# A change to a kernel

A Trainium2 kernel in raw Bass. Each change is traced through the code before it is run; then its result is given, and at the end why.

## The kernel

This version passes the check below. Parts that the changes do not touch are left out, as marked.

~~~python
from contextlib import ExitStack
import concourse.bass as bass
from concourse import mybir
F32 = mybir.dt.float32
BF16 = mybir.dt.bfloat16
U32 = mybir.dt.uint32
I32 = mybir.dt.int32
ALU = mybir.AluOpType
ACT = mybir.ActivationFunctionType
AX = mybir.AxisListType.X
P = 128
B, SEQ, D = 8, 256, 256
TILES = B * SEQ // P
SPARE = 4
KC = D // P
CTX = 77
H, HD, PAD = 16, 16, 32
# ... lines 18 to 22 left out
E_ROUTED, E_ALL, EH = 8, 10, 128
# ... lines 24 to 29 left out
PACKS = {
# ... lines 31 to 45 left out
ROWS = {
# ... lines 47 to 51 left out
    "L2_ffn": [], "L3_attn": [],
    "L3_xattn": [],
    "L3_ffn": [],
}
# ... lines 56 to 61 stand in the diff
        ("L2_ffn_gx", KC), ("L2_ffn_gs", KC), ("L3_attn_ba", KC), ("L3_attn_bb", KC), ("L3_attn_bc", KC),
        ("L3_attn_g", KC), ("L3_attn_be", KC), ("L3_attn_h0", KC), ("L3_ffn_cb1", KC), ("L3_ffn_cb2", 1),
        ("L3_ffn_cb3", 1), ("L3_ffn_gb1", 1), ("L3_ffn_gb2", 1), ("sign", 1), ("mean", 1), ("one", 1), ("halves", 2),
        ("L3_xattn_bf", 1)]
# ... lines 66 to 68 left out
def Bag(**things):
    return type("Bag", (), things)
def places(fields):
    at, out = 0, {}
    for name, n in fields:
        out[name] = (at, n)
        at += n
    return out, at
COMMON = ("done", "dve_step", "z", "zT_ps", "zT", "qkv_ps", "q", "kv", "s_ps", "s_sb", "prob", "probT_ps", "probT_a",
          "probT_v", "o_ps", "raw", "back_ps", "o", "oT_ps", "oT", "out_ps", "ctx")
class SignalPool:
    def __init__(self, nc, ctx):
        self.nc, self.ctx, self.sems, self.raised, self.own = nc, ctx, {}, {}, {}
# ... lines 82 to 88 stand in the diff
    def lanes(self, name, n):
# ... lines 90 to 94 left out
class Signals:
    def __init__(self, pool, stage, trips, lanes, ahead=(), **per):
        self.stage, self.trips, self.lanes, self.per = stage, trips, lanes, per
        at = {n: pool.called(stage, n) for n in per}
        self.sems = {n: pool.lanes(at[n], lanes) for n in per}
        self.before = [(sem, value) for n in ("done", "zT") if n in pool.sems
                       for sem, value in zip(pool.sems[n], pool.raised[n]) if value]
        self.base = {n: list(pool.raised[at[n]]) for n in per}
        for n, k in per.items():
            for lane in range(lanes):
                pool.raised[at[n]][lane] += trips * k + (n in ahead)
        self.ends = [pool.raised["done"][lane] for lane in (0, 1)]
    def up(self, name, lane=0):
        return self.sems[name][lane], 1
    def at(self, name, lane, trip, n):
        k = self.per[name]
        assert n <= k, (self.stage, name, n, k)
        return self.sems[name][lane], trip * k + (self.base[name][lane] + n)
class Chain:
    def __init__(self, eng, sig, lane, trip, name="dve_step"):
        self.eng, self.sig, self.lane, self.trip, self.name, self.n = eng, sig, lane, trip, name, 0
    def link(self, ins):
        self.n += 1
        ins.then_inc(*self.sig.up(self.name, self.lane))
        self.eng.wait_ge(*self.sig.at(self.name, self.lane, self.trip, self.n))
    def close(self):
        assert self.n == self.sig.per[self.name], (self.sig.stage, self.n)
# ... lines 122 to 124 left out
class Carve:
    def __init__(self, tensor, size, at=0):
        self.tensor, self.size, self.at = tensor, size, at
    def take(self, *shape, dt=None):
        n = 1
        for s in shape:
            n *= s
        words = n if dt is None else (n + 1) // 2
        ap = self.tensor[:, self.at:self.at + words]
        self.at += words
        assert self.at <= self.size, (self.at, self.size)
        if dt is not None:
            ap = ap.bitcast(dt)
        if len(shape) == 2:
            ap = ap.rearrange("p (a b) -> p a b", a=shape[0])
        if len(shape) == 3:
            ap = ap.rearrange("p (a b c) -> p a b c", a=shape[0], b=shape[1])
        return ap
def enter(k, eng, sig):
    for sem, value in sig.before:
        eng.wait_ge(sem, value)
    sem, value = k.loaded[sig.stage]
    if value:
        eng.wait_ge(sem, value)
# ... lines 149 to 156 left out
def w_of(k, stage, name, rows=None):
    at, n = k.pack[stage][name]
# ... lines 159 to 161 left out
    at, n = k.rows[stage][name]
    return k.rowslot[stage][0:1, at:at + n]
def spread_of(k, stage, name):
    at, n = k.spread[stage][name]
    return k.slot[stage][:, at:at + n]
def col_of(k, name, c=0, parts=P):
    at, _ = k.colpos[name]
    return k.cols[0:parts, at + c:at + c + 1]
def scalar_of(k, name, parts=P):
# ... lines 171 to 173 left out
    at, n = k.maskpos[name]
# ... lines 175 to 180 left out
    for _ in range(3):
# ... lines 182 to 187 left out
        ins = v.bn_stats(st[:, 6 * t:6 * t + 6], src[:, t, :])
# ... lines 189 to 191 left out
        ins = v.bn_aggr(st[:, 12 + 2 * t:14 + 2 * t], st[:, 6 * t:6 * t + 6])
# ... lines 193 to 196 left out
        ins = v.tensor_scalar(dst[:, t, :], src[:, t, :], st[:, 12 + 2 * t:13 + 2 * t], st[:, 18 + t:19 + t],
                              ALU.subtract, ALU.mult)
    return ins
def norms_plan(k, stage, split=0):
    earlier = STAGES[STAGES.index(stage) - 1]
    fresh = 0 if earlier in k.stats_ready else {"L0_attn": TILES, "L3_attn": 2}.get(stage, 4)
    return Bag(sig=Signals(k.signals, stage, 1, 1, dve_step=2 + (fresh > 0) + RSQRT_STEPS,
                           **({"n_step": 2 + RSQRT_STEPS} if split else {})),
               fresh=fresh, ready=k.stats_ready.get(earlier), split=split)
def stats_vector(k, dve, sig, lane, trip, lanes=2):
# ... lines 207 to 211 left out
def norms_vector(k, dve, s):
    v = k.nc.vector
    ch = Chain(dve, s.sig, 0, 0)
    hold(k, dve, "vector")
    of = lambda t: k.stats[:, 6 * (SPARE + t):6 * (SPARE + t + 1)]
    for t in range(TILES - s.fresh, TILES):
        ins = v.bn_stats(of(t), k.xs[:, SPARE + t, :])
    if s.fresh:
        ch.link(ins)
    else:
        dve.wait_ge(*s.ready)
    hold(k, dve, "vector")
    for t in range(TILES):
        ins = v.bn_aggr(k.norm[:, t, :], of(t))
    ch.link(ins)
    ch.link(v.tensor_scalar(k.var, k.norm[:, 0:TILES, 1:2].rearrange("p t o -> p (t o)"), LN_EPS, None, ALU.add))
    rsqrt(k, ch.link, k.rstd[:, 0:TILES], k.var, k.newton)
    ch.close()
def norms_part_vector(k, dve, s, part):
    v = k.nc.vector
    first, last = (0, s.split) if part == 0 else (s.split, TILES)
    ch = Chain(dve, s.sig, 0, 0, "n_step" if part else "dve_step")
    sem, value = s.ready
    dve.wait_ge(sem, value - (TILES - last) // 2)
    hold(k, dve, "vector")
    for t in range(first, last):
        ins = v.bn_aggr(k.norm[:, t, :], k.stats[:, 6 * (SPARE + t):6 * (SPARE + t + 1)])
    ch.link(ins)
    var = k.var[:, first:last]
    ch.link(v.tensor_scalar(var, k.norm[:, first:last, 1:2].rearrange("p t o -> p (t o)"), LN_EPS, None, ALU.add))
    rsqrt(k, ch.link, k.rstd[:, first:last], var, k.newton[:, first:last])
    ch.close()
def ln_apply(k, trip, lane, lanes, dst):
    x, tiles = x_of(k, trip, lane, lanes), bass.ts(trip * lanes + lane, 2)
    norm, rstd = k.norm[:, tiles, :], k.rstd[:, tiles]
    for t in (0, 1):
        ins = k.nc.vector.tensor_scalar(dst[:, t, :], x[:, t, :], norm[:, t, 0:1], rstd[:, t:t + 1], ALU.subtract,
                                        ALU.mult)
# ... lines 250 to 263 left out
        ins = k.nc.tensor.matmul(out, lhsT, rhs, start=start and i == 0, stop=i == n - 1)
    if row is not None:
        ins = k.nc.tensor.matmul(out, k.ones[0:1, 0:out.shape[0]], row, start=False, stop=True)
# ... lines 267 to 269 left out
def proj_token(k, out, src, t, w, row=None, kc=KC):
    return products(k, out, [(src[:, c, t:t + P], w[:, c, :]) for c in range(kc)], row)
def zT_tensor(k, pe, sig, trip, bufs, at=1):
# ... lines 273 to 275 left out
def zT_scalar(k, act, sig, trip, bufs, at=1):
# ... lines 277 to 280 left out
def lane_buffers(k, lanes=2):
    c = Carve(k.arena, k.arena_size)
    bufs = []
    for _ in range(lanes):
# ... lines 285 to 291 stand in the diff
               vw=PAD if wide else VW, scale=1.0 / 16.0 if wide else 0.25)
def step(a, n, at):
    return Bag(a=a, n=n, at=at % 2)
def narrow_signals(a):
    per = dict(kv_ps=1, kv=1, q_ps=1, q=1, s_ps=a.rounds, top=a.rounds, part=4, mT_ps=1, mT=1, t_ps=a.rounds,
               prob=a.rounds, o_ps=2, raw=2, back_ps=1, rec=1, o=1)
    if a.causal:
        per.update(z=1, zT_ps=1, zT=1, k_ps=1, k=1)
    return {a.p + name: n for name, n in per.items()}
def narrow_buffers(c, st, causal, zs=1, door=None):
    keys = 2 * (SEQ if causal else CTX)
    return Bag(stage=st, z=[(door or c).take(2, D) for _ in range(zs)], zT=c.take(KC, SEQ), qT=[c.take(KC, SEQ) for _ in (0, 1)],
               kT=[c.take(KC, keys) for _ in (0, 1)], v=[c.take(1 + causal, H, VW) for _ in (0, 1)],
               m=c.take(2, 4, 4), rest=c.take(2, 4, 4), parts=c.take(2, 4, PAD, dt=BF16), mT=c.take(SEQ, dt=BF16),
               gap=c.take(0 if door is None else 1280), prob=c.take(4, 4 * SEQ), prob1=c.take(4, 512 * causal), raw=c.take(4, SEQ), rec=c.take(2, H),
# ... lines 307 to 309 left out
def after(eng, s, u, name, i=1):
    if u is not None:
        eng.wait_ge(*s.sig.at(u.a.p + name, 0, u.n, i))
# ... lines 313 to 318 left out
def pair_scores_tensor(k, pe, s, u, before, r):
    qT, kT = s.qT[u.at], s.kT[u.at] if u.a.wide else keys_of(s, u)
# ... lines 321 to 355 left out
    src = k.ps[:, HI:HI + 4, :]
    if not u.a.causal:
        out, src = s.m[:, r], src[:, :, 0:4 * CTX].rearrange("p i (j f) -> p i j f", j=4)
    elif r == 0:
        out, src = s.m[:, 0], src.rearrange("p i (j f) -> p i j f", j=4)
    else:
        out, src = s.m[:, 1, :, 2 * r - 2:2 * r], src.rearrange("p i (j f) -> p i j f", j=2)
# ... lines 363 to 367 left out
    done = s.sig.up(u.a.p + "part")
# ... lines 369 to 376 left out
def turn_tops_tensor(k, pe, s, u, b, at=0):
# ... lines 378 to 380 left out
        ins = k.nc.tensor.transpose(out[:, t * P:(t + 1) * P], s.parts[:, t].rearrange("p i r -> p (i r)"),
                                    k.identb[:, :])
    ins.then_inc(*s.sig.up(u.a.p + "mT_ps"))
def turn_tops_scalar(k, act, s, u, b, at=0):
    after(act, s, u, "mT_ps")
    k.nc.scalar.activation(s.mT, k.ps[:, b, at:at + P].bitcast(BF16), ACT.Copy).then_inc(*s.sig.up(u.a.p + "mT"))
def turned_pair(k, s, u, c, q, keys, at, fresh):
    n = q.stop - q.start
    for ab in (0, 1):
# ... lines 390 to 393 left out
        if u.a.wide:
            kT, qT = s.kT[u.at][:, j, keys], s.qT[u.at][:, j, q]
        else:
            kT, qT = cut(keys_of(s, u)[:, c, :], half=2)[:, ab, keys], s.qT[u.at][:, c, q]
# ... lines 398 to 401 left out
def turned_scores_tensor(k, pe, s, u, r):
# ... lines 403 to 406 left out
    every, later, first, second = slice(0, SEQ), slice(P, SEQ), slice(0, P), slice(P, SEQ)
    if not u.a.causal:
        ins = turned_pair(k, s, u, r, every, slice(0, CTX), 0, True)
# ... lines 410 to 417 left out
        ins = turned_pair(k, s, u, r - 1, every, first, 0, False)
# ... lines 419 to 434 left out
        at = j % 2 * SEQ
# ... lines 436 to 464 left out
def turn_tensor(k, src, out):
    for c in range(KC):
        for t in (0, 1):
            ins = k.nc.tensor.transpose(out[:, (2 * c + t) * P:(2 * c + t + 1) * P], src[:, t, c * P:(c + 1) * P],
                                        k.ident[:, :])
    return ins
# ... lines 471 to 497 left out
        ins = proj_feature(k, k.ps[:, b, c * SEQ:(c + 1) * SEQ], w_of(k, s.stage, "wk" + u.a.w, KC), s.zT, c * P, P)
# ... lines 499 to 506 left out
        ins = proj_token(k, k.ps[:, b, t * D:(t + 1) * D], s.zT, t * P, w_of(k, s.stage, "wv" + u.a.w, KC))
# ... lines 508 to 515 left out
        ins = proj_feature(k, k.ps[:, b, c * SEQ:(c + 1) * SEQ], w_of(k, s.stage, "wq" + u.a.w, KC), src, c * P, P)
# ... lines 517 to 520 left out
        ins = k.nc.scalar.activation(s.qT[u.at][:, c, :], k.ps[:, b, c * SEQ:(c + 1) * SEQ], ACT.Identity,
                                     bias=col_of(k, f"{s.stage}_bq{u.a.w}", c))
    ins.then_inc(*s.sig.up(u.a.p + "q"))
def turned_z_tensor(k, pe, s, u, b):
    after(pe, s, u, "z")
    turn_tensor(k, s.z[u.n % len(s.z)], k.ps[:, b, :]).then_inc(*s.sig.up(u.a.p + "zT_ps"))
def turned_z_scalar(k, act, s, u, b):
    after(act, s, u, "zT_ps")
    k.nc.scalar.activation(flat(s.zT), k.ps[:, b, :], ACT.Copy).then_inc(*s.sig.up(u.a.p + "zT"))
def turned_z_vector(k, dve, s, u, before):
    after(dve, s, before, "zT_ps")
    hold(k, dve, "vector")
    for t in (2 * u.n, 2 * u.n + 1):
        ins = k.nc.vector.tensor_scalar(s.z[u.n % len(s.z)][:, t % 2, :], k.xs[:, SPARE + t, :], k.norm[:, t, 0:1],
                                        k.rstd[:, t:t + 1], ALU.subtract, ALU.mult)
    ins.then_inc(*s.sig.up(u.a.p + "z"))
def token_out_tensor(k, s, src, w, b, kc=KC):
    for t in (0, 1):
        ins = proj_token(k, k.ps[:, b, t * D:(t + 1) * D], src, t * P, w, None, kc)
# ... lines 540 to 544 left out
        ins = k.nc.vector.bn_stats(k.stats[:, 6 * (SPARE + t):6 * (SPARE + t + 1)], k.xs[:, SPARE + t, :])
# ... lines 546 to 563 left out
    at = lambda i: steps[i] if 0 <= i < len(steps) else None
# ... lines 565 to 568 left out
    s.oT, s.norms = c.take(KC, SEQ), norms_plan(k, st, READY)
    a = narrow("", False)
    s.steps = [step(a, n, n) for n in range(B)]
    s.sig = Signals(k.signals, st, B, 1, z=1, zT_ps=1, zT=1, oT_ps=1, oT=1, out_ps=1, biased=1, done=1, stats=1,
                    **narrow_signals(a))
# ... lines 574 to 577 left out
        now, last, older, soon, _ = neighbours(s.steps, p)
# ... lines 579 to 623 left out
        now, last, _, soon, _ = neighbours(s.steps, p)
# ... lines 625 to 646 left out
        now, last, _, soon, later = neighbours(s.steps, p)
# ... lines 648 to 709 left out
    return Bag(st=c.take(2, 6), mv=c.take(2, 2), var=c.take(2), rstd=c.take(2), t=c.take(2), z=c.take(2, D),
               zb=c.take(KC, SEQ, dt=BF16), u=c.take(KC * SEQ), power=c.take(KC * SEQ), near=c.take(KC * SEQ),
               q=c.take(KC, SEQ, dt=BF16), y=c.take(2, D, dt=BF16), kernel=c.take(KC, D, dt=BF16), scale=c.take(1),
               **{n: c.take(2) for n in ("r", "rh", "rl", "sh", "sl", "e", "part", "r1", "r2")})
# ... lines 714 to 744 left out
        ins = proj_token(k, k.ps[:, 2, t * D:(t + 1) * D], s.f.q, t * P, s.f.kernel)
# ... lines 746 to 758 left out
    v.tensor_tensor(x, x, f.y, ALU.add).then_inc(*s.sig.up("done"))
# ... lines 760 to 1600 left out
GROUPS = NH1 // 4
# ... lines 1602 to 1604 left out
LAG, PROBS = 3, 5
# ... lines 1606 to 1969 left out
SC = SLOTS // P
# ... lines 1971 to 2615 left out
def slots_plan(k):
# ... lines 2617 to 2631 left out
    sig = Signals(k.signals, "L2_ffn", B, 1, z=1, zT_ps=1, zT=1, early_lT_ps=1, ex=1, l=1, l_ps=1, cmax=1, comb=1,
# ... lines 2633 to 2635 left out
                  g_step=34, done=1, stats=1)
# ... lines 2637 to 2708 left out
def processed_tensor(k, pe, s, e, half, first, last):
    w2 = w_of(k, "L2_ffn", "w2", E_SLOT_HID // P)
    if first == 0:
# ... lines 2712 to 2714 left out
        elif e:
            pe.wait_ge(*s.sig.at("slotted", 0, e - 1, 1))
# ... lines 2717 to 2770 left out
def combine_turn_tensor(k, pe, s, f):
    pe.wait_ge(*s.sig.at("slots", 0, f, 1))
    comb = s.buf.l.rearrange("p (t n) -> p t n", t=2)
    for n in range(SC):
        for t in (0, 1):
# ... lines 2776 to 2784 stand in the diff
    return ins
def scan_ab_tensor(k, pe, s, n):
# ... lines 2787 to 2810 stand in the diff
        if f:
# ... lines 2812 to 2822 left out
        if n is not None:
            scan_c_tensor(k, pe, s, n)
        if e is not None:
# ... lines 2826 to 2831 stand in the diff
        if f is not None:
            dispatch_turn_tensor(k, pe, s, f)
        if e is not None:
# ... lines 2835 to 2842 stand in the diff
            combine_turn_tensor(k, pe, s, f)
# ... lines 2844 to 2850 left out
        k.nc.scalar.activation(s.buf.hT[:, j, :], k.ps[:, 4 + j % 2, :], ACT.Gelu).then_inc(*s.sig.up("hid"))
# ... lines 2852 to 2858 stand in the diff
    for c in range(KC):
        ins = k.nc.scalar.activation(dst[:, c, :], k.ps[:, b, c * SEQ:(c + 1) * SEQ], fn, bias=col_of(k, bias, c))
    return ins
def scan_ab_scalar(k, act, s, n):
# ... lines 2863 to 2878 stand in the diff
        if f:
# ... lines 2880 to 2885 left out
        if f is not None:
            act.wait_ge(*sig.at("l", 0, f, 1))
            for i in range(SC):
                ins = a(buf.ex[:, i, :], buf.l[:, i * SEQ:(i + 1) * SEQ], ACT.Exp,
                        bias=buf.m[:, i:i + 1], accum_out=buf.m[:, SC + i:SC + i + 1])
# ... lines 2891 to 2893 left out
        if f is not None:
            act.wait_ge(*sig.at("cmax", 0, f, 1))
            comb = buf.l.rearrange("p (t n) -> p t n", t=2)
            for t in (0, 1):
# ... lines 2898 to 2903 stand in the diff
            act.wait_ge(*sig.at("dispT_ps", 0, f, 1))
# ... lines 2905 to 2910 stand in the diff
                ins = a(buf.slotsT[:, c, :], flat(k.ps[:, 2 * c:2 * c + 2, :]), ACT.Copy,
                        scale=col_of(k, "L2_ffn_gx", c))
# ... lines 2913 to 2917 left out
def processed_vector(k, dve, s, e, half):
    dve.wait_ge(*s.sig.at("proc_ps", 0, e, half + 1))
# ... lines 2920 to 2932 stand in the diff
        ch.link(ins)
# ... lines 2934 to 2940 left out
        for t in (0, 1):
# ... lines 2942 to 2948 stand in the diff
        dve.wait_ge(*s.sig.at("g_a", 0, n, 1))
        for c in range(KC):
            ins = v.tensor_tensor_scan(g.prod[:, c, :], g.a[:, c, :], g.ones, 1.0, ALU.mult, ALU.mult)
        ch.link(ins)
        ch.link(v.tensor_scalar(flat(g.a), flat(g.prod), 1e-8, None, ALU.add))
        ch.link(v.reciprocal(flat(g.a), flat(g.a)))
    else:
        dve.wait_ge(*s.sig.at("g_b", 0, n, 1))
        ch.link(v.tensor_tensor(flat(g.a), flat(g.b), flat(g.a), ALU.mult))
        for c in range(KC):
            ins = v.tensor_tensor_scan(g.sum[:, c, :], g.a[:, c, :], g.ones, 0.0, ALU.add, ALU.mult)
        ch.link(ins)
        for c in range(KC):
            ins = v.scalar_tensor_tensor(g.b[:, c, :], g.sum[:, c, :], col_of(k, "L3_attn_h0", c), g.prod[:, c, :],
                                         ALU.add, ALU.mult)
        ch.link(ins)
        dve.wait_ge(*s.sig.at("g_c", 0, n, 1))
        v.tensor_tensor(flat(g.b), flat(g.b), flat(g.c), ALU.mult).then_inc(*s.sig.up("g_o"))
# ... lines 2967 to 2973 stand in the diff
def L2_ffn_vector(k, dve, s):
# ... lines 2975 to 2981 stand in the diff
        elif f is not None:
            ch = Chain(dve, sig, 0, f)
# ... lines 2984 to 2986 left out
            rms_vector(k, ch, buf.z, buf.zn, buf.sq, buf.norm, 2).then_inc(*sig.up("z"))
# ... lines 2988 to 2993 stand in the diff
            v.tensor_reduce(buf.m[:, 0:SC], logits.rearrange("p b (c t) -> p (b c) t", c=2), AX, ALU.max, negate=True)
# ... lines 2995 to 3006 left out
        if n is not None:
            scan_sums_vector(k, dve, s, n, scan, 0)
        if f is not None:
            dve.wait_ge(*sig.at("dispT_ps", 0, f, 1))
# ... lines 3011 to 3016 stand in the diff
            scan_done_vector(k, dve, s, n, scan)
        if e is not None:
# ... lines 3019 to 3024 left out
            ins.then_inc(*sig.up("slotted"))
        if f is not None:
            dve.wait_ge(*sig.at("combT_ps", 0, f, 1))
            if e is not None:
                dve.wait_ge(*sig.at("slotted", 0, e, 1))
            v.tensor_copy(flat(buf.combT[:, SC // 2:SC, :]), flat(k.ps[:, 2:4, :])).then_inc(*sig.up("combT_v"))
            ch.link(v.reciprocal(buf.rec, buf.m[:, 2 * SC + 2:2 * SC + 4]))
            ch.close()
FW = 2 * HD
# ... lines 3034 to 3050 stand in the diff
    ctxT, wf = k.ctxT[:, :, u.n * CTX:(u.n + 1) * CTX], w_of(k, s.stage, "wf", 4)
    for c in range(4):
        ins = k.nc.tensor.matmul(k.ps[:, b, c * CTX:(c + 1) * CTX], wf[:, c, :], ctxT[:, c // 2, :], start=True,
                                 stop=True)
    ins.then_inc(*s.sig.up("k_ps"))
def features_v_tensor(k, s, u, b):
    ctxT, wv = k.ctxT[:, :, u.n * CTX:(u.n + 1) * CTX], w_of(k, s.stage, "wv", KC)
    products(k, k.ps[0:CTX, b, 0:D], [(ctxT[:, c, :], wv[:, c, :]) for c in range(KC)]).then_inc(*s.sig.up("v_ps"))
def features_q_tensor(k, s, u, b):
    wf = w_of(k, s.stage, "wf", 4)
    for c in range(4):
        half = slice(c % 2 * 64, (c % 2 + 1) * 64)
        ins = k.nc.tensor.matmul(k.ps[:, b + c % 2, c // 2 * SEQ:(c // 2 + 1) * SEQ], wf[half, c, :],
                                 s.zT[half, c // 2, :], start=True, stop=True, skip_group_check=True)
    ins.then_inc(*s.sig.up("q_ps"))
# ... lines 3066 to 3072 left out
def features_q_scalar(k, act, s, u, b):
    after(act, s, u, "q_ps")
    k.nc.scalar.activation(s.qT[u.at].rearrange("p (c f) q -> p f c q", f=2),
                           k.ps[:, b:b + 2, :].rearrange("p f (c q) -> p f c q", c=2), ACT.Exp,
                           scale=col_of(k, "sign"), bias=s.bias).then_inc(*s.sig.up("q"))
def features_k_scalar(k, act, s, u, b):
    after(act, s, u, "k_ps")
    k.nc.scalar.activation(flat(s.kT[u.at]), k.ps[:, b, 0:4 * CTX], ACT.Exp, scale=col_of(k, "sign"), bias=s.bias)\
        .then_inc(*s.sig.up("k"))
def features_v_scalar(k, act, s, u):
    v, vz = s.v[u.at][0:CTX, 0], cut(s.vz[0:CTX], h=H)
    after(act, s, u, "vz")
    k.nc.scalar.activation(v[:, :, 0:HD], vz, ACT.Exp)
    k.nc.scalar.activation(v[:, :, HD:FW], vz, ACT.Exp, scale=-1.0).then_inc(*s.sig.up("kv"))
def features_v_vector(k, dve, s, u, b):
    after(dve, s, u, "v_ps")
    if u.n:
        dve.wait_ge(*s.sig.at("kv", 0, u.n - 1, 1))
    k.nc.vector.tensor_tensor(s.vz[0:CTX], k.ps[0:CTX, b, 0:D], spread_of(k, s.stage, "bv")[0:CTX], ALU.add)\
        .then_inc(*s.sig.up("vz"))
def features_mean_vector(k, dve, s, u, b):
    v = k.nc.vector
    after(dve, s, u, "sumT_ps")
    v.reciprocal(s.rec,
                 k.ps[:, b, 256:512].rearrange("p (t i j) -> p t j i", t=2, i=4)[:, :, 0:4, :]).then_inc(*s.sig.up("rec"))
# ... lines 3098 to 3103 left out
def wide_turn_tensor(k, s, b):
    for c in range(4):
        for t in (0, 1):
            ins = k.nc.tensor.transpose(k.ps[:, b + c // 2, (c % 2 * 2 + t) * P:(c % 2 * 2 + t + 1) * P],
# ... lines 3108 to 3126 stand in the diff
            features_sums_tensor(k, s, last, 2)
# ... lines 3128 to 3140 left out
            pair_back_tensor(k, pe, s, last)
# ... lines 3142 to 3172 stand in the diff
            pair_raw_scalar(k, act, s, last, 1)
            act.wait_ge(*s.sig.at("sum_ps", 0, last.n, 1))
            k.nc.scalar.activation(s.sums, k.ps[:, 2, 0:SEQ], ACT.Copy).then_inc(*s.sig.up("sum"))
        if not now:
            for d in (0, 1):
# ... lines 3178 to 3183 stand in the diff
        if soon:
            features_k_scalar(k, act, s, soon, 3)
        if last:
# ... lines 3187 to 3222 stand in the diff
            duo_z_vector(k, s.ahead, 1)
        if not now:
            for d in (0, 1):
                duo_zT_vector(k, dve, s.ahead, d)
            coupling_consts_vector(k, dve, s.ahead)
            duo_z_vector(k, s.ahead, 2)
        if soon:
            features_v_vector(k, dve, s, soon, 2)
        if later:
# ... lines 3232 to 3239 stand in the diff
DUO = 2 * SEQ
DUOS = B // 2
UNITS = CYCLES * DUOS
def coupling_plan(k):
    st = "L3_ffn"
    c = Carve(k.arena, k.arena_size, LAST)
    s = Bag(stage=st, norms=norms_plan(k, st, READY), z=[c.take(4, D) for _ in range(DUOS)],
            oT=[c.take(KC, DUO) for _ in range(DUOS)], h1=[c.take(KC, DUO) for _ in (0, 1)], h2=c.take(DUO),
            h3=c.take(DUO), th=c.take(DUO), c=c.take(2, SEQ), turn=[c.take(KC, SEQ) for _ in (0, 1)],
            sums=c.take(KC, B), g1=c.take(B), g2=c.take(B), gf=c.take(B), base=c.take(B), cn4=c.take(P), gc3=c.take(P),
# ... lines 3250 to 3297 left out
def global_net_tensor(k, pe, s, i):
    if i == 0:
        w = w_of(k, s.stage, "gc1", KC)
        pe.wait_ge(*s.start.at("sums", 0, DUOS - 1, 1))
# ... lines 3302 to 3433 left out
def coupling_consts_vector(k, dve, s):
    v = k.nc.vector
    dve.wait_ge(*k.loaded["L3_ffn"])
# ... lines 3437 to 3467 left out
def store_sync(k, sp, s, out):
    for n in range(B):
        sp.wait_ge(*s.sig.at("done", 0, n, 1))
        sp.dma_start(out[2 * n:2 * n + 2, :, :].rearrange("t p d -> p t d"), x_at(k, n)).then_inc(s.sig.sems["stored"][0], 16)
    sp.wait_ge(*s.sig.at("stored", 0, B - 1, 16))
STEPS = dict(slots_prep=13, L2_ffn=16)
def build(nc, a):
    ctx = ExitStack()
    with ctx:
        sb = lambda name, shape, dt=F32: ctx.enter_context(nc.sbuf_tensor(name, shape, dt))
# ... lines 3478 to 3489 stand in the diff
        row_start[STAGES[0]] = slot_size[1] - sizes[STAGES[0]][1]
        assert in_slot(STAGES[1]) <= row_start[STAGES[0]]
        for st in STAGES:
# ... lines 3493 to 3517 left out
        sem = lambda name: ctx.enter_context(nc.semaphore(name))
        k.held = {e: sem("held_" + e) for e in ("vector", "gpsimd", "tensor")}
        x_loaded, const_loaded, k.mem_loaded = sem("x_loaded"), sem("const_loaded"), sem("mem_loaded")
        slot_loaded = [sem(f"weights_{i}_loaded") for i in (0, 1)]
# ... lines 3522 to 3535 left out
        s["L2_ffn"] = slots_plan(k)
# ... lines 3537 to 3542 stand in the diff
        ends["L2_ffn"] = [s["L2_ffn"].sig.at("slotted", 0, B - 1, 1)]
        ends["L3_attn"] = [s["L2_ffn"].sig.at("done", 0, B - 1, 1)]
# ... lines 3545 to 3552 left out
        @block.sync
# ... lines 3554 to 3566 stand in the diff
                for name in SPREAD.get(st, []):
                    sp.dma_start(spread_of(k, st, name), a[st + "_" + name].unsqueeze(0).broadcast_to([P, D]))\
                        .then_inc(sem, 16)
            sp.dma_start(k.xs[:, SPARE:SPARE + TILES, :], a["x"].rearrange("t p d -> p t d")).then_inc(x_loaded, 16)
# ... lines 3571 to 3573 left out
            sp.dma_start(first.z_mem[0:MEM, :], a["mem"][:, :]).then_inc(k.mem_loaded, 16)
            sp.dma_start(first.b12[0:3, :], a["b12"].unsqueeze(0).broadcast_to([3, HID + D])).then_inc(k.mem_loaded, 16)
            sp.dma_start(first.b2_all, a["b12"][HID:HID + D].unsqueeze(0).broadcast_to([P, D]))\
                .then_inc(k.mem_loaded, 16)
            for tile, name in constants:
                dst = tile[:, :, :] if name == "ctxT" else tile[:, :]
                src = a[name].rearrange("(c p) t -> p c t", p=P) if name == "ctxT" else a[name][:, :]
                sp.dma_start(dst, src).then_inc(const_loaded, 16)
            sp.dma_start(k.scalars[:, :], a["scalars"].broadcast_to([P, len(SCALARS)])).then_inc(const_loaded, 16)
            sp.dma_start(k.fp8_bias, a["fp8_bias"].unsqueeze(0).broadcast_to([P, D])).then_inc(const_loaded, 16)
# ... lines 3584 to 3635 left out
def layouts(i):
# ... lines 3637 to 3651 left out
    def put(st, **w):
        parts = [w[n] for n, _ in PACKS[st]]
# ... lines 3654 to 3657 left out
    def put_rows(st, **r):
        parts = [r[n].reshape(-1) for n, _ in ROWS[st]]
# ... lines 3660 to 3766 left out
~~~

## The check

Each version is built for the chip and then run in the instruction-level simulator with its race detector on. The run must end, and the outputs must be finite and agree with the reference within bounds. A version can fail by a data race, a semaphore race, a deadlock, NaN or inf, wrong values, a read of memory that it has not written, or a refusal by the build. The simulator fills memory that was never written with NaN and refuses most reads of bytes that still belong to an earlier tile. The race detector takes semaphore waits and drains, with what follows from them, as order. Queue order serves between TensorE's matmuls and transposes, except in the row-tile case below; on another engine it does not order a compute instruction's write after an earlier compute instruction's read, whatever the distance. It also counts as data races, when nothing orders them, two engines on one PSUM bank and 32-partition quadrant, reads included; two matmuls from different row tiles of one tiling mode into one bank and quadrant; and two Pool instructions in which different Q7 cores both read or both write the same 16 partitions, the cores being counted from each operand's start partition. A wait on an engine's compute instruction covers its earlier compute instructions. Most reads of SBUF or PSUM bytes last written under another tensor's name are refused, padding included.

## Change 1, to the kernel above

~~~diff
--- before.py
+++ after.py
@@ -56,6 +56,7 @@
 SPREAD = {"L0_xattn": ["bv", "bo"], "L0_ffn": ["rb"], "L1_attn": ["ln1_g", "ln1_b", "ln2_g", "ln2_b", "bv", "ff2b"], "L1_xattn": ["bv1", "bv2", "bo2"],
           "L2_xattn": ["bv", "bo"], "L3_xattn": ["bv", "fcb"]}
 STAGES = list(PACKS)
+AT = {"L3_xattn": 6144}
 COLS = [("L0_attn_b1", 8), ("L0_xattn_bq", KC), ("L0_xattn_bk", KC), ("L1_attn_bq", KC), ("L1_attn_bk", KC),
         ("L1_attn_ff1b", 4), ("L1_xattn_bq1", KC), ("L1_xattn_bk1", KC), ("L1_xattn_bo1", KC),
         ("L1_xattn_bq2", KC), ("L1_xattn_bk2", KC), ("L2_xattn_bq", KC), ("L2_xattn_bk", KC),
@@ -82,7 +83,7 @@
     def called(self, stage, name):
         if name in COMMON:
             return name
-        if name.startswith("early_"):
+        if name.startswith(("early_", "g_")):
             return f"{name}_of_{stage}"
         own = self.own.setdefault(stage, {})
         return own.setdefault(name, f"of_stage_{len(own)}")
@@ -285,7 +286,7 @@
         bufs.append(Bag(z=c.take(2, D), zT=c.take(KC, SEQ), st=c.take(22)))
     return c, bufs
 LO, HI = 0, 4
-DOOR, LAST = 25344, 13000
+DOOR, LAST = 25344, 13300
 READY = TILES - 4
 def narrow(p, causal, w="", wide=False):
     return Bag(p=p, causal=causal, rounds=3 if causal else 2, nk=P if causal else CTX, w=w, wide=wide,
@@ -2776,9 +2777,11 @@
             ins = k.nc.tensor.transpose(k.ps[:, n // 2, (n % 2 * 2 + t) * P:(n % 2 * 2 + t + 1) * P],
                                         comb[:, t, n * P:(n + 1) * P], k.ident[:, :])
     ins.then_inc(*s.sig.up("combT_ps"))
+def scan_banks(n):
+    return Bag(z=7, a=4, b=5, c=4, out=4) if n < B - 1 else Bag(z=0, a=1, b=0, c=1, out=2)
 def scan_z_tensor(k, pe, s, n):
     pe.wait_ge(*s.sig.at("g_z", 0, n, 1))
-    turn_tensor(k, s.g.zn, k.ps[:, 7, :]).then_inc(*s.sig.up("g_zT_ps"))
+    turn_tensor(k, s.g.zn, k.ps[:, scan_banks(n).z, :]).then_inc(*s.sig.up("g_zT_ps"))
 def scan_in_tensor(k, w, src, b):
     for c in range(KC):
         ins = proj_feature(k, k.ps[:, b, c * SEQ:(c + 1) * SEQ], w_of(k, "L3_attn", w, KC), src, c * P, P)
@@ -2787,24 +2790,24 @@
     pe.wait_ge(*s.sig.at("g_zT", 0, n, 1))
     if n + 1 < B:
         pe.wait_ge(*s.sig.at("hid", 0, n + 1, 8))
-    scan_in_tensor(k, "wa", s.g.zT, 4)
-    scan_in_tensor(k, "wb", s.g.zT, 5).then_inc(*s.sig.up("g_ab_ps"))
+    scan_in_tensor(k, "wa", s.g.zT, scan_banks(n).a)
+    scan_in_tensor(k, "wb", s.g.zT, scan_banks(n).b).then_inc(*s.sig.up("g_ab_ps"))
 def scan_c_tensor(k, pe, s, n):
     pe.wait_ge(*s.sig.at("g_a", 0, n, 1))
-    scan_in_tensor(k, "wc", s.g.zT, 4).then_inc(*s.sig.up("g_c_ps"))
+    scan_in_tensor(k, "wc", s.g.zT, scan_banks(n).c).then_inc(*s.sig.up("g_c_ps"))
 def scan_out_tensor(k, pe, s, n):
     pe.wait_ge(*s.sig.at("g_o", 0, n, 1))
     if n + 1 < B:
         pe.wait_ge(*s.sig.at("hid", 0, n + 1, 16))
     for t in (0, 1):
         for c in range(KC):
-            ins = k.nc.tensor.transpose(k.ps[:, 4, (2 * t + c) * P:(2 * t + c + 1) * P],
+            ins = k.nc.tensor.transpose(k.ps[:, scan_banks(n).out, (2 * t + c) * P:(2 * t + c + 1) * P],
                                         s.g.b[:, c, t * P:(t + 1) * P], k.ident[:, :])
     ins.then_inc(*s.sig.up("g_out_ps"))
 def L2_ffn_tensor(k, pe, s):
     enter(k, pe, s.prep)
     pe.wait_ge(*k.loaded["L3_attn"])
-    for step in range(B + 2):
+    for step in range(B + 1):
         e, f, n = in_steps(step - 1), in_steps(step), in_steps(step - 2)
         if e is not None:
             hidden_tensor(k, pe, s, e, 0, 0, 4)
@@ -2826,6 +2829,8 @@
             processed_tensor(k, pe, s, e, 0, 2, 3)
         if f is not None:
             logits_turn_tensor(k, pe, s, f)
+        if step == B:
+            turned_z_tensor(k, pe, s.ahead, s.ahead.steps[0], 3)
         if e is not None:
             processed_tensor(k, pe, s, e, 0, 3, 4)
             hidden_tensor(k, pe, s, e, 1, 0, 4)
@@ -2835,8 +2840,17 @@
             hidden_tensor(k, pe, s, e, 1, 4, 8)
         if f is not None:
             slots_tensor(k, pe, s, f)
+        if step == B:
+            pe.wait_ge(*k.loaded["L3_xattn"])
+            features_v_tensor(k, s.ahead, s.ahead.steps[0], 2)
+            after(pe, s.ahead, s.ahead.steps[0], "zT")
+            features_k_tensor(k, s.ahead, s.ahead.steps[0], 3)
         if e is not None:
             processed_tensor(k, pe, s, e, 1, 0, 4)
+        if step == B:
+            after(pe, s.ahead, s.ahead.steps[0], "k")
+            after(pe, s.ahead, s.ahead.steps[0], "kv")
+            features_q_tensor(k, s.ahead, s.ahead.steps[0], 2)
         if n is not None:
             scan_out_tensor(k, pe, s, n)
         if f is not None:
@@ -2852,7 +2866,7 @@
 def scan_z_scalar(k, act, s, n):
     act.wait_ge(*s.sig.at("g_zT_ps", 0, n, 1))
     for c in range(KC):
-        ins = k.nc.scalar.activation(s.g.zT[:, c, :], k.ps[:, 7, c * SEQ:(c + 1) * SEQ], ACT.Identity,
+        ins = k.nc.scalar.activation(s.g.zT[:, c, :], k.ps[:, scan_banks(n).z, c * SEQ:(c + 1) * SEQ], ACT.Identity,
                                      bias=col_of(k, "L3_attn_be", c), scale=col_of(k, "L3_attn_g", c))
     ins.then_inc(*s.sig.up("g_zT"))
 def scan_in_scalar(k, dst, b, fn, bias):
@@ -2863,16 +2877,16 @@
     act.wait_ge(*s.sig.at("g_ab_ps", 0, n, 1))
     if n:
         act.wait_ge(*s.sig.at("g_out_ps", 0, n - 1, 1))
-    scan_in_scalar(k, s.g.a, 4, ACT.Sigmoid, "L3_attn_ba").then_inc(*s.sig.up("g_a"))
-    scan_in_scalar(k, s.g.b, 5, ACT.Identity, "L3_attn_bb").then_inc(*s.sig.up("g_b"))
+    scan_in_scalar(k, s.g.a, scan_banks(n).a, ACT.Sigmoid, "L3_attn_ba").then_inc(*s.sig.up("g_a"))
+    scan_in_scalar(k, s.g.b, scan_banks(n).b, ACT.Identity, "L3_attn_bb").then_inc(*s.sig.up("g_b"))
 def scan_c_scalar(k, act, s, n):
     act.wait_ge(*s.sig.at("g_c_ps", 0, n, 1))
-    scan_in_scalar(k, s.g.c, 4, ACT.Identity, "L3_attn_bc").then_inc(*s.sig.up("g_c"))
+    scan_in_scalar(k, s.g.c, scan_banks(n).c, ACT.Identity, "L3_attn_bc").then_inc(*s.sig.up("g_c"))
 def L2_ffn_scalar(k, act, s):
     sig, buf, a = s.sig, s.buf, k.nc.scalar.activation
     flat = lambda ap: ap.rearrange("p b f -> p (b f)")
     enter(k, act, s.prep)
-    for step in range(B + 2):
+    for step in range(B + 1):
         e, f, n = in_steps(step - 1), in_steps(step), in_steps(step - 2)
         if e is not None:
             gelu_scalar(k, act, s, e, 0, 0, 4)
@@ -2898,6 +2912,8 @@
                 ins = a(comb[:, t, :], flat(k.ps[:, 2 * t:2 * t + 2, :]), ACT.Exp,
                         bias=buf.m[:, 2 * SC + t:2 * SC + t + 1], accum_out=buf.m[:, 2 * SC + 2 + t:2 * SC + 3 + t])
             ins.then_inc(*sig.up("comb"))
+        if step == B:
+            turned_z_scalar(k, act, s.ahead, s.ahead.steps[0], 3)
         if e is not None:
             gelu_scalar(k, act, s, e, 1, 0, 4)
         if f is not None:
@@ -2905,6 +2921,11 @@
             a(buf.disp[:, 0, :], flat(k.ps[:, 0:2, :]), ACT.Copy).then_inc(*sig.up("dispT_a"))
         if e is not None:
             gelu_scalar(k, act, s, e, 1, 4, 8)
+        if step == B:
+            act.wait_ge(*s.ahead.ready.at("early_signed", 0, 0, 1))
+            features_k_scalar(k, act, s.ahead, s.ahead.steps[0], 3)
+            features_v_scalar(k, act, s.ahead, s.ahead.steps[0])
+            features_q_scalar(k, act, s.ahead, s.ahead.steps[0], 2)
         if f is not None:
             act.wait_ge(*sig.at("slots_ps", 0, f, 1))
             for c in range(KC):
@@ -2920,13 +2941,17 @@
     k.nc.vector.tensor_copy(s.buf.out[:, 4 * half:4 * half + 4, :].rearrange("p n d -> p (n d)"),
                             k.ps[:, 6:8, :].rearrange("p b f -> p (b f)")).then_inc(*s.sig.up("proc"))
 def scan_z_vector(k, dve, s, n, ch):
+    scan_norm_vector(k, dve, s, n, ch, 0)
+    scan_norm_vector(k, dve, s, n, ch, 1)
+def scan_norm_vector(k, dve, s, n, ch, again):
     v, g = k.nc.vector, s.g
     tiles = [k.xs[:, SPARE + 2 * n + t, :] for t in (0, 1)]
-    dve.wait_ge(*s.sig.at("slotted", 0, n, 1))
-    if n:
-        dve.wait_ge(*s.sig.at("done", 0, n - 1, 1))
-        dve.wait_ge(*s.sig.at("g_zT_ps", 0, n - 1, 1))
-    for src, dst in ((tiles, g.z), ([g.z[:, 0, :], g.z[:, 1, :]], g.zn)):
+    if not again:
+        dve.wait_ge(*s.sig.at("slotted", 0, n, 1))
+        if n:
+            dve.wait_ge(*s.sig.at("done", 0, n - 1, 1))
+            dve.wait_ge(*s.sig.at("g_zT_ps", 0, n - 1, 1))
+    for src, dst in (([g.z[:, 0, :], g.z[:, 1, :]], g.zn),) if again else ((tiles, g.z),):
         hold(k, dve, "vector")
         for t in (0, 1):
             ins = v.bn_stats(g.st[:, t, :], src[t])
@@ -2942,7 +2967,8 @@
             ins = v.tensor_scalar(dst[:, t, :], src[t], g.mv[:, t, 0:1], g.rstd[:, t:t + 1], ALU.subtract, ALU.mult)
         if dst is g.z:
             ch.link(ins)
-    ins.then_inc(*s.sig.up("g_z"))
+    if again:
+        ins.then_inc(*s.sig.up("g_z"))
 def scan_sums_vector(k, dve, s, n, ch, part):
     v, g = k.nc.vector, s.g
     if part == 0:
@@ -2967,7 +2993,7 @@
 def scan_done_vector(k, dve, s, n, ch):
     v, g, x = k.nc.vector, s.g, x_at(k, n)
     dve.wait_ge(*s.sig.at("g_out_ps", 0, n, 1))
-    ch.link(v.tensor_tensor(g.z, g.z, k.ps[:, 4, :].rearrange("p (t d) -> p t d", t=2), ALU.add))
+    ch.link(v.tensor_tensor(g.z, g.z, k.ps[:, scan_banks(n).out, :].rearrange("p (t d) -> p t d", t=2), ALU.add))
     v.tensor_tensor(x, x, g.z, ALU.add).then_inc(*s.sig.up("done"))
     ch.close()
     batch_stats_vector(k, dve, s, n)
@@ -2975,7 +3001,7 @@
     sig, buf, v = s.sig, s.buf, k.nc.vector
     flat = lambda ap: ap.rearrange("p b f -> p (b f)")
     enter(k, dve, s.prep)
-    for step in range(B + 2):
+    for step in range(B + 1):
         e, f, n = in_steps(step - 1), in_steps(step), in_steps(step - 2)
         if f == 0:
             ch = s.first
@@ -2988,6 +3014,10 @@
         if n is not None:
             scan = Chain(dve, sig, 0, n, "g_step")
             scan_z_vector(k, dve, s, n, scan)
+        if step == B:
+            norms_part_vector(k, dve, s.ahead.norms, 0)
+            features_constants_vector(k, dve, s.ahead)
+            turned_z_vector(k, dve, s.ahead, s.ahead.steps[0], None)
         if f is not None:
             dve.wait_ge(*sig.at("early_lT_ps", 0, f, 1))
             logits = k.ps[:, logits_bank(f):logits_bank(f) + 4, :]
@@ -3011,6 +3041,10 @@
             v.tensor_copy(buf.disp[:, 1, :], flat(k.ps[:, 2:4, :])).then_inc(*sig.up("dispT_v"))
         if n is not None:
             scan_sums_vector(k, dve, s, n, scan, 1)
+        if step == B:
+            dve.wait_ge(*k.loaded["L3_xattn"])
+            features_v_vector(k, dve, s.ahead, s.ahead.steps[0], 2)
+            turned_z_vector(k, dve, s.ahead, s.ahead.steps[1], s.ahead.steps[0])
         if e is not None:
             processed_vector(k, dve, s, e, 1)
         if n is not None:
@@ -3034,17 +3068,19 @@
 def features_plan(k):
     st = "L3_xattn"
     c = Carve(k.arena, k.arena_size)
-    s = Bag(stage=st, z=[c.take(2, D)], zT=c.take(KC, SEQ), qT=[c.take(4, SEQ) for _ in (0, 1)],
+    z = [Carve(k.arena, k.arena_size, DOOR).take(2, D)]
+    s = Bag(stage=st, z=z, prob=c.take(4, 4 * SEQ), raw=c.take(4, SEQ), sums=c.take(SEQ), o=c.take(2, H * FW),
+            oT=c.take(4, SEQ), gap=c.take(768), zT=c.take(KC, SEQ), qT=[c.take(4, SEQ) for _ in (0, 1)],
             kT=[c.take(4, CTX) for _ in (0, 1)], v=[c.take(1, H, FW) for _ in (0, 1)], vz=c.take(D), m=c.take(2, 4, 4),
-            rest=c.take(2, 4, 4), parts=c.take(2, 4, PAD, dt=BF16), mT=c.take(SEQ, dt=BF16), prob=c.take(4, 4 * SEQ),
-            raw=c.take(4, SEQ), sums=c.take(SEQ), rec=c.take(2, 4, 4), o=c.take(2, H * FW), oT=c.take(4, SEQ),
-            pick_sum=c.take(4, PAD), bias=c.take(1), norms=norms_plan(k, st))
+            rest=c.take(2, 4, 4), parts=c.take(2, 4, PAD, dt=BF16), mT=c.take(SEQ, dt=BF16), rec=c.take(2, 4, 4),
+            pick_sum=c.take(4, PAD), bias=c.take(1), norms=norms_plan(k, st, READY))
+    assert c.at <= LAST, c.at
     a = narrow("", False, "", True)
     s.steps = [step(a, n, n) for n in range(B)]
     s.sig = Signals(k.signals, st, B, 1, z=1, zT_ps=1, zT=1, oT_ps=1, oT=1, out_ps=1, biased=1, done=1, stats=1, k_ps=1,
                     k=1, v_ps=1, vz=1, sum_ps=1, sum=1, sumT_ps=1,
                     **{name: n for name, n in narrow_signals(a).items() if name != "kv_ps"})
-    s.ready = Signals(k.signals, st, 1, 1, signed=1, zeros=1)
+    s.ready = Signals(k.signals, st, 1, 1, early_signed=1, early_zeros=1)
     k.stats_ready[st] = s.sig.at("stats", 0, B - 1, 1)
     return s
 def features_k_tensor(k, s, u, b):
@@ -3108,19 +3144,14 @@
                                         s.o[:, t, c * P:(c + 1) * P], k.ident[:, :])
     return ins
 def L3_xattn_tensor(k, pe, s):
-    enter(k, pe, s.sig)
-    pe.wait_ge(*s.ready.at("signed", 0, 0, 1))
-    first = s.steps[0]
-    turned_z_tensor(k, pe, s, first, 3)
-    features_v_tensor(k, s, first, 2)
-    after(pe, s, first, "zT")
-    features_k_tensor(k, s, first, 3)
-    after(pe, s, first, "kv")
-    features_q_tensor(k, s, first, 2)
+    scan = s.behind
+    pe.wait_ge(*s.ready.at("early_signed", 0, 0, 1))
     for p in range(B + 1):
         now, last, older, soon, _ = neighbours(s.steps, p)
         if now:
             pair_scores_tensor(k, pe, s, now, last, 0)
+        if p == 1:
+            pe.wait_ge(*scan.sig.at("g_c", 0, B - 1, 1))
         if last:
             after(pe, s, older, "done")
             pair_outputs_tensor(k, pe, s, last, older, 1)
@@ -3142,31 +3173,42 @@
         if soon:
             after(pe, s, soon, "zT")
             features_k_tensor(k, s, soon, 3)
+        if p == 0:
+            scan_z_tensor(k, pe, scan, B - 1)
         if now:
             turn_tops_tensor(k, pe, s, now, 3, 384)
             turned_scores_tensor(k, pe, s, now, 0)
+        if p == 0:
+            scan_ab_tensor(k, pe, scan, B - 1)
         if last:
             after(pe, s, last, "o")
             wide_turn_tensor(k, s, 0).then_inc(*s.sig.up("oT_ps"))
-        if soon:
+        if p == 1:
+            scan_out_tensor(k, pe, scan, B - 1)
+        elif soon:
             features_v_tensor(k, s, soon, 2)
         if now:
             turned_scores_tensor(k, pe, s, now, 1)
-        if soon:
+        if p == 0:
+            scan_c_tensor(k, pe, scan, B - 1)
+        if p == 1:
+            pe.wait_ge(*scan.sig.at("done", 0, B - 1, 1))
+            features_v_tensor(k, s, soon, 2)
+        elif soon:
             after(pe, s, soon, "kv")
             features_q_tensor(k, s, soon, 2)
         if last:
             after(pe, s, last, "oT")
             token_out_tensor(k, s, s.oT, w_of(k, s.stage, "fc", 4), 1, 4).then_inc(*s.sig.up("out_ps"))
+        if p == 1:
+            after(pe, s, soon, "kv")
+            features_q_tensor(k, s, soon, 2)
+        if p == 0:
+            pe.wait_ge(*scan.sig.at("g_b", 0, B - 1, 1))
         if now:
             pair_outputs_tensor(k, pe, s, now, last, 0)
 def L3_xattn_scalar(k, act, s):
-    enter(k, act, s.sig)
-    act.wait_ge(*s.ready.at("signed", 0, 0, 1))
-    turned_z_scalar(k, act, s, s.steps[0], 3)
-    features_k_scalar(k, act, s, s.steps[0], 3)
-    features_v_scalar(k, act, s, s.steps[0])
-    features_q_scalar(k, act, s, s.steps[0], 2)
+    scan = s.behind
     for p in range(B + 1):
         now, last, _, soon, _ = neighbours(s.steps, p)
         if last:
@@ -3178,6 +3220,8 @@
                 duo_zT_scalar(k, act, s.ahead, d)
         if soon:
             turned_z_scalar(k, act, s, soon, 3)
+        if p == 0:
+            scan_z_scalar(k, act, scan, B - 1)
         if now:
             turn_tops_scalar(k, act, s, now, 3, 384)
             turned_probs_scalar(k, act, s, now, 0)
@@ -3187,36 +3231,50 @@
             after(act, s, last, "oT_ps")
             k.nc.scalar.activation(flat(s.oT), k.ps[:, 0:2, :].rearrange("p b f -> p (b f)"), ACT.Copy)\
                 .then_inc(*s.sig.up("oT"))
-        if soon:
+        if soon and p != 1:
             features_v_scalar(k, act, s, soon)
         if now:
             turned_probs_scalar(k, act, s, now, 1)
+        if p == 0:
+            scan_ab_scalar(k, act, scan, B - 1)
+            scan_c_scalar(k, act, scan, B - 1)
+        if p == 1:
+            features_v_scalar(k, act, s, soon)
         if soon:
             features_q_scalar(k, act, s, soon, 2)
         if now:
             pair_raw_scalar(k, act, s, now, 0)
-def L3_xattn_vector(k, dve, s):
+def features_constants_vector(k, dve, s):
     v = k.nc.vector
-    enter(k, dve, s.sig)
     v.memset(s.parts, 0.0)
     v.memset(s.pick_sum, 0.0)
-    v.tensor_tensor(s.bias, col_of(k, "L3_xattn_bf"), col_of(k, "sign"), ALU.mult).then_inc(*s.ready.up("zeros"))
-    dve.wait_ge(*s.ready.at("zeros", 0, 0, 1))
+    v.tensor_tensor(s.bias, col_of(k, "L3_xattn_bf"), col_of(k, "sign"), ALU.mult).then_inc(*s.ready.up("early_zeros"))
+    dve.wait_ge(*s.ready.at("early_zeros", 0, 0, 1))
     for j in range(4):
         ins = v.memset(s.pick_sum[:, j, j:j + 1], 1.0)
-    ins.then_inc(*s.ready.up("signed"))
-    norms_vector(k, dve, s.norms)
-    turned_z_vector(k, dve, s, s.steps[0], None)
-    features_v_vector(k, dve, s, s.steps[0], 2)
-    turned_z_vector(k, dve, s, s.steps[1], s.steps[0])
+    ins.then_inc(*s.ready.up("early_signed"))
+def L3_xattn_vector(k, dve, s):
+    scan, n = s.behind, B - 1
+    chain = Chain(dve, scan.sig, 0, n, "g_step")
+    scan_norm_vector(k, dve, scan, n, chain, 0)
     for p in range(B + 1):
         now, last, _, soon, later = neighbours(s.steps, p)
         if now:
             pair_tops_vector(k, dve, s, now, 0)
+            if p == 0:
+                scan_norm_vector(k, dve, scan, n, chain, 1)
             pair_tops_vector(k, dve, s, now, 1)
             split_tops_vector(k, dve, s, now)
+        if p == 0:
+            features_v_vector(k, dve, s, soon, 2)
+            scan_sums_vector(k, dve, scan, n, chain, 0)
+            turned_z_vector(k, dve, s, later, soon)
+            scan_sums_vector(k, dve, scan, n, chain, 1)
+            continue
         if last:
             features_mean_vector(k, dve, s, last, 2)
+        if p == 1:
+            scan_done_vector(k, dve, scan, n, chain)
         if p == B - 1:
             norms_part_vector(k, dve, s.ahead.norms, 0)
             duo_z_vector(k, s.ahead, 0)
@@ -3232,8 +3290,10 @@
             turned_z_vector(k, dve, s, later, soon)
         if last:
             batch_done_vector(k, dve, s, last.n, 1)
+        if p == 1:
+            norms_part_vector(k, dve, s.norms, 1)
 def L3_xattn_gpsimd(k, pool, s):
-    enter(k, pool, s.sig)
+    pool.wait_ge(*k.loaded["L3_xattn"])
     for n in range(B):
         bias_gpsimd(k, pool, s, n, "z", "fcb")
 CYCLES = 3
@@ -3478,12 +3538,14 @@
         k = Bag(nc=nc, pack={}, rows={}, spread={}, slot={}, rowslot={}, loaded={}, steps=STEPS, stats_ready={})
         sizes = {}
         for st in STAGES:
-            k.pack[st], n = places(PACKS[st])
+            pack, n = places(PACKS[st])
             _, m = places(ROWS[st])
             spread, d = places([(name, D) for name in SPREAD.get(st, [])])
-            k.spread[st] = {name: (at + n + m, w) for name, (at, w) in spread.items()}
+            first_at = AT.get(st, 0)
+            k.pack[st] = {name: (first_at + at, w) for name, (at, w) in pack.items()}
+            k.spread[st] = {name: (first_at + at + n + m, w) for name, (at, w) in spread.items()}
             sizes[st] = (n, m, d)
-        in_slot = lambda st: sizes[st][0] + sizes[st][2] + (sizes[st][1] if st != STAGES[0] else 0)
+        in_slot = lambda st: AT.get(st, 0) + sizes[st][0] + sizes[st][2] + (sizes[st][1] if st != STAGES[0] else 0)
         slot_size = [max(in_slot(st) for st in STAGES[i::2]) for i in (0, 1)]
         slot_size[1] = max(slot_size[1], in_slot(STAGES[1]) + sizes[STAGES[0]][1])
         row_start = {st: sizes[st][0] for st in STAGES}
@@ -3537,6 +3599,7 @@
         s["L3_xattn"] = features_plan(k)
         s["L3_ffn"] = coupling_plan(k)
         s["L2_attn"].ahead, s["L2_xattn"].ahead, s["L3_xattn"].ahead = s["L2_xattn"], s["L2_ffn"], s["L3_ffn"]
+        s["L2_ffn"].ahead, s["L3_xattn"].behind = s["L3_xattn"], s["L2_ffn"]
         ends = {st: [(sem, value) for sem, value in zip(s[st].sig.sems["done"], s[st].sig.ends) if value]
                 for st in s if st != "L0_xattn"}
         ends["L0_ffn"] = [s["L0_xattn"].sig.at("done", 0, B - 1, 1)]
@@ -3554,13 +3617,15 @@
         def _(sp):
             def load(st):
                 i = STAGES.index(st)
-                if i >= 2:
+                if st in AT:
+                    sp.wait_ge(*k.loaded[STAGES[i - 2]])
+                elif i >= 2:
                     for sem, value in ends[STAGES[i - 2]]:
                         sp.wait_ge(sem, value)
                 n, m, _ = sizes[st]
                 sem, _ = k.loaded[st]
                 if n:
-                    sp.dma_start(k.slot[st][:, 0:n], a["w_" + st][:, :]).then_inc(sem, 16)
+                    sp.dma_start(k.slot[st][:, AT.get(st, 0):AT.get(st, 0) + n], a["w_" + st][:, :]).then_inc(sem, 16)
                 if m:
                     sp.dma_start(k.rowslot[st][0:1, row_start[st]:row_start[st] + m], a["r_" + st][:, :])\
                         .then_inc(sem, 16)
~~~

### Trace

1. The diff, in order.
- `AT` puts the L3_xattn weights at word 6144 of their slot.
- `called` gives each `g_` signal its own semaphore.
- `LAST` goes from 13000 to 13300.
- `scan_banks(n)`: batches 0 to 6 keep banks 7, 4, 5, 4, 4. Batch 7 takes z=0, a=1, b=0, c=1, out=2.
- The three L2_ffn loops shrink from B+2 to B+1 steps. At step 8 they gain the L3_xattn prologue in banks 2 and 3.
- `scan_z_vector` is split in two.
- `features_plan` gets a new arena order, z at DOOR, norms split at READY, and `early_signed`, `early_zeros`.
- All four L3_xattn `enter` calls go. Scan 7 is spread over p=0 and p=1, and norms part 1 closes p=1.
- `build` shifts the pack and spread offsets, and the L3_xattn load waits for the L2_ffn load instead of its end.

2. Trips. In step 8, e=7, f=None, n=6; in step 7, n=5. Scans 0 to 6 stay in L2_ffn and scan 7 runs in L3_xattn. Each batch is scanned once.

3. Arena of L3_xattn, in words: prob 4096, raw 1024 (5120), sums 256 (5376), o 1024 (6400), oT 1024 (7424), gap 768 (8192), zT 512 (8704), qT 2048 (10752), kT 616 (11368), v 1024 (12392), vz 256 (12648), m and rest 64 (12712), parts 128 (12840), mT 128 (12968), rec 32 (13000), pick_sum 128 (13128), bias 1 (13129). `assert c.at <= LAST` holds at 13300. Where the L2_ffn buffers and `g` lie is left out, so their overlap with 8192 to 13129 cannot be settled.

4. Does z at DOOR (25344 to 25856) meet the coupling buffers? From 13300: z 4096, oT 4096, h1 2048, h2, h3 and th 1536 reach 25076, so `c` covers 25076 to 25588 and `turn` follows. The ahead calls are `norms_part_vector`, `duo_z_vector`, `duo_zT_*` and `coupling_consts_vector`; by name they fill norms, z, oT and constants, not `c` or `turn`. No conflict is shown.

5. Weights. `w_of`, `spread_of` and the DMA all use the offset of 6144. `sp.wait_ge(*k.loaded[STAGES[i - 2]])` lets the L2_ffn increments land in full before new ones on that slot's semaphore, as the Trainium skill's DMA page asks. The size of the L2_ffn pack is left out. The L3_attn weights are replaced after `done` 7, and `done` 7 follows scan 7's last matmul. This closes.

6. Shared names. L3_xattn now has n_step, biased, stats, k_ps, k, v_ps, vz, sum_ps, sum, sumT_ps, q_ps, top, part, mT_ps, mT, t_ps, rec as `of_stage_0` to `of_stage_16`. The numbered L2_ffn signal still pending at p=1 is `stats`, last in its list. Names seen before it: ex, l, l_ps, cmax, comb, dispT_ps, dispT_a, dispT_v, combT_ps, combT_v, slots_ps, slots, hid, proc_ps, proc, slotted. These are 16, and a `combT_a` for the scalar half would make 17, putting stats outside the range. The exact list is left out; with only 16 it would share with `rec`. This stays a lesser doubt.

7. Banks of scan 7. z goes to bank 0. `scan_ab_tensor` waits `g_zT` before wb overwrites bank 0. `scan_c_tensor` waits `g_a` before bank 1 is rewritten. At p=0 `g_b` is waited before the outputs, at p=1 `g_c` before the second outputs. The order is complete for banks 0 and 1.

8. Bank 2 at p=1. `scan_out_tensor` follows `after(pe, s, last, "o")`. `features_mean_vector` reads bank 2 before `scan_done_vector`. Then `pe.wait_ge(*scan.sig.at("done", 0, B - 1, 1))` precedes `features_v_tensor(k, s, soon, 2)`. Could this deadlock? The Vector queue reaches `scan_done_vector` without needing v_ps of step 2, and Tensor reaches scan_out with `g_o` raised at p=0. No cycle is found, provided `o` is raised in the left-out tail of `features_mean_vector`; nothing else in the Vector loop raises it.

9. Norms. Part 0 waits the stats value minus (16-12)//2 = 2, hence batch 5, finished in step 7. Part 1 waits batch 7, whose stats come from `scan_done_vector` earlier in p=1. Tiles 12 to 15 are first used for batch 6, much later.

10. Banks 2 and 3 at step 8. `turned_z_tensor(..., 3)` waits z of batch 0 from Vector, queued after the step-7 read of banks 2 and 3 for `combT_v` and a linked reciprocal. Scalar's slots read is covered because the hidden products consume slotsT. Ordered.

11. Banks 4 to 7 at the join. `pair_tops_vector` reads `k.ps[:, HI:HI + 4, :]`, so the p=0 scores go to banks 4 to 7. Which Vector reads there come last? Vector at step 8 runs, in order: `scan_sums_vector` part 1 (raises `g_o` 6), `features_v_vector` (raises vz), `turned_z_vector` of step 1, `processed_vector(k, dve, s, e, 1)`, then `scan_done_vector` for n=6. The fourth copies `k.ps[:, 6:8, :]`; the fifth reads `k.ps[:, scan_banks(n).out, :]`, bank 4.

12. What holds Tensor back? After the last processed products it waits `k` and `kv`, writes q_ps, and runs `scan_out_tensor` for n=6, which waits `g_o` 6 and `hid`. L3_xattn then opens with `pe.wait_ge(*s.ready.at("early_signed", 0, 0, 1))`, raised near the start of Vector's step 8, and goes to `pair_scores_tensor(k, pe, s, now, last, 0)` with `last` None. `kv` reaches back only to vz, and `q` follows q_ps on Scalar. Each reaches Vector no later than `features_v_vector` or `g_o`, all ahead of both reads in step 11.

13. Did something order this before? Yes: `enter(k, pe, s.sig)` waited the `before` value of `done`, which covers every L2_ffn `done`, and Vector's earlier reads with it. That wait left with the block. The `done` wait that was added comes at p=1, too late. The body of `pair_scores_tensor` is partly left out. Its printed arguments carry no scan, and at p=0 it has no earlier step; the printed lines contain no substitute.

14. Consequence. `g_out_ps` 6 releases Vector's read of bank 4 while Tensor proceeds to the scores in bank 4, same partitions. The copy of banks 6 and 7 is equally unordered. The Trainium skill's PSUM page makes a TensorE write and a VectorE read in one bank and quadrant at once a collision, and asks for semaphores by bank and quadrant. Queue order on Tensor does nothing for Vector's read.

15. Weighing. The missing Tensor wait on `done` 6 (and on `proc` 7) is a race on any schedule and is met at p=0. The shared-semaphore doubt and the unseen arena positions rank below it. A data race in banks 4 to 7 is forecast, with a left-out wait inside `pair_scores_tensor` as the main way to a pass.

Verdict before the run: it fails with a data race (chance of passing: 24 in 100).

### Result

The version failed with a data race.

~~~text
PsumBankConflict: PSUM bank conflict (core 0): PE WRITE(ps) and the earlier DVE READ(ps) both use PSUM bank 4, partitions 0-31, and nothing orders them: the earlier instruction is DVE instruction #5004 and engine PE is only synchronized with DVE instructions through #5003.
Prior Instruction I-28551 : DVE TensorTensor wait:S[g_out_ps_of_L2_ffn_0]>=7 out=[dt.float32@arena_set+20804:[[27300, 128], [1, 512]]] in=[dt.float32@arena_set+20804:[[27300, 128], [1, 512]], dt.float32@ps_set+2048:[[4096, 128], [1, 512]]] op=AluOpType.add  update:S[g_step_of_L2_ffn_0]++1
Current Instruction I-15187 :  PE Matmult wait:S[kv_0]>=34 out=[dt.float32@ps_set+2048:[[4096, 128], [1, 77]]] in=[dt.float32@arena_set+10752:[[27300, 32], [1, 77]], dt.float32@arena_set+8704:[[27300, 32], [1, 128]]] start_tensor_calc=True stop_tensor_calc=True tile_size=(32, 128) tile_position=(0, 0) 
~~~

## Trying a fix

Steps 11 to 14 found it: the bank 4 read of DVE instruction #5004, released by `g_out_ps_of_L2_ffn_0` at 7, belongs to scan 6; PE reaches its score matmul knowing DVE only through #5003. Before `pair_scores_tensor`, PE needs `done` 6, which also covers the copy of banks 6 and 7.

~~~diff
--- before.py
+++ after.py
@@ -3147,4 +3147,5 @@
     scan = s.behind
     pe.wait_ge(*s.ready.at("early_signed", 0, 0, 1))
+    pe.wait_ge(*scan.sig.at("done", 0, B - 2, 1))
     for p in range(B + 1):
         now, last, older, soon, _ = neighbours(s.steps, p)
~~~

`done` 6 is raised after the bank 4 read and after `processed_vector` for half 1, so both Vector reads precede the scores. Everything Vector needs to reach it, including `g_out_ps` 6, is issued earlier by Tensor, so no cycle arises. Scan 7 keeps its own waits. The remaining risk is a second fault hidden so far: a shared `of_stage` semaphore for `stats`, or an arena overlap in left-out lines. A pass is the likelier outcome. Chance of passing: 72 in 100.

The patched version failed with a data race.

~~~text
PsumBankConflict: PSUM bank conflict (core 0): DVE READ(ps) and the earlier PE WRITE(ps) both use PSUM bank 6, partitions 0-31, and nothing orders them: the earlier instruction is PE instruction #11555 and engine DVE is only synchronized with PE instructions through #11544. Two engines may not access one 2048-byte PSUM bank within the same 32-partition quadrant at the same time, reads included and whether or not their bytes overlap (here partitions 0-127 on PE and 0-127 on DVE): the bank is one single-ported RAM per partition and the hardware does not arbitrate. On trn2 the NEFF runs to completion and NRT reports TRAINIUM_NC_ERROR_TYPE_PSUM_COLLISION (NRT_EXEC_COMPLETED_WITH_ERR, code 1004), a colliding read can return corrupted data and a colliding Activation or DVE write is mostly dropped; measured for every pairing of a PE write, an Activation read or write and a DVE read or write in one block, clean across quadrants and across banks. Order the two with a semaphore wait, or put them on different banks. (neuron-cc's scheduler fences such pairs, in a pass concourse does not run; Til
~~~

### A second try, on top of the first

The run shows the patch fell short: the bank 4 conflict is gone, and a read of the same group, later in the same Vector step, now shows. The message, cut at its end, has DVE reading bank 6 after PE write #11555, with DVE synchronized through PE #11544 only. In `L2_ffn_vector` the left-out lines that end in `ins.then_inc(*sig.up("slotted"))` stand after `scan_done_vector`, hence after `done` 6. They likely read bank 6, since `processed_tensor` waits for `slotted` of the previous batch. `done` 6 therefore releases the scores in banks 4 to 7 one Vector block too early; #11555 is likely such a score matmul. Tensor needs `slotted` 7. It follows `done` 6 on Vector, so one wait covers every read.

~~~diff
--- before.py
+++ after.py
@@ -3147,5 +3147,5 @@
     scan = s.behind
     pe.wait_ge(*s.ready.at("early_signed", 0, 0, 1))
-    pe.wait_ge(*scan.sig.at("done", 0, B - 2, 1))
+    pe.wait_ge(*scan.sig.at("slotted", 0, B - 1, 1))
     for p in range(B + 1):
         now, last, older, soon, _ = neighbours(s.steps, p)
~~~

`slotted` 7 is Vector's last signal of step 8, behind the copy of banks 6 and 7, the bank 4 read and the final addition, so the scores follow them all. Its products are issued by Tensor inside `L2_ffn_tensor`, so no cycle is expected. The risks left are the numbered semaphore that `slotted` may share with an L3_xattn name, and a later fault in scan 7 that this stop still hides. Chance of passing: 77 in 100.

The patched version passed the check.

The pass confirms that `slotted` 7, queued behind `done` 6 on Vector, covers both reads that the two messages named; the patched version was not run on a chip. That the second read lies in the left-out lines before `slotted` was a guess, which the pass supports. The patch cures the fault. All first scores, those in banks 4 and 5 too, wait for that last Vector block.

## Why change 1 failed

The deciding rule is on the Trainium skill's PSUM page: two engines on one bank and quadrant need a semaphore between them, reads included. A wait on an engine's compute instruction covers the compute instructions that engine ran before it, and nothing queued behind it.

In the passing kernel `enter(k, pe, s.sig)` waited for the last L2_ffn `done`. That is batch 7's, raised in step 9, after both the add of scan 6 and the block that raises `slotted` 7 in step 8. The removed line therefore protected two groups of Vector reads, and `done` 6 gave back only the first.

By that page an overlap on a chip raises `PSUM_COLLISION` and can return wrong data, so a chip is exposed too (not run).

The trace in hindsight. Steps 11 and 13 decided it: the late Vector add in bank 4 and the lost `enter` wait. Step 11's list of the last Vector reads is short by one: the block that ends in `slotted`, partly left out, stands behind `scan_done_vector` and likely holds the bank 6 read of the second message.

Step 14 is false in "The copy of banks 6 and 7 is equally unordered". That copy is queued before DVE #5004, and Tensor was synchronized through #5003, so it was covered. Step 15's missing wait on "`proc` 7" is false for the same reason, and step 12 is no full account of what holds Tensor back: some order that is not printed covers the copy.

Steps 3, 6 and 8 rested partly on left-out lines. The patched version leaves arena places, semaphore names and the `o` order alone and passes, which settles those doubts for this check only.

To carry over. When a stage's entry wait is removed so that its work overlaps the previous stage, list on every engine the last access, read or write, to each PSUM bank and quadrant, left-out blocks included, and find the waits that put it before the first new access there by another engine.
